# A change to a kernel

A Trainium2 kernel in Tile. Each change is traced through the code before it is run; then its result is given, and at the end why.

## The inputs

The reference program's inputs, by name, type and shape:

~~~text
x: float32 [128, 128, 128, 1]
L0_tok_w1: float32 [8, 8, 1, 64]
L0_tok_g1: float32 [64]
L0_tok_b1: float32 [64]
L0_tok_m1: float32 [64]
L0_tok_v1: float32 [64]
L0_tok_w2: float32 [4, 4, 64, 256]
L0_tok_g2: float32 [256]
L0_tok_b2: float32 [256]
L0_tok_m2: float32 [256]
L0_tok_v2: float32 [256]
L0_attn_Wq: float32 [256, 256]
L0_attn_Wk: float32 [256, 256]
L0_attn_Wv: float32 [256, 256]
L0_attn_w_mlp: float32 [32]
L0_attn_b_mlp: float32 [1]
L0_ffn_norm_w: float32 [256]
L0_ffn_router_w: float32 [4, 256]
L0_ffn_router_b: float32 [4]
L0_ffn_qkv_w: float32 [4, 192, 64]
L0_ffn_proj_w: float32 [4, 64, 64]
L0_ffn_proj_b: float32 [4, 64]
L0_ffn_out_w: float32 [256, 256]
L1_attn_Wq: float32 [256, 256]
L1_attn_bq: float32 [256]
L1_attn_Wk: float32 [256, 256]
L1_attn_bk: float32 [256]
L1_attn_Wv: float32 [256, 256]
L1_attn_bv: float32 [256]
L1_ffn_gate_w: float32 [256, 8]
L1_ffn_gate_b: float32 [8]
L1_ffn_w1: float32 [8, 256, 1024]
L1_ffn_b1: float32 [8, 1024]
L1_ffn_w2: float32 [8, 1024, 256]
L1_ffn_b2: float32 [8, 256]
~~~

## The kernel

This version passes the check below. Parts that the changes do not touch are left out, as marked.

~~~python
from contextlib import ExitStack
import numpy as np
import concourse.bass as bass
import concourse.tile as tile
from concourse import mybir
from concourse.bass_types import dram_disjoint_views
from concourse.masks import make_identity
from concourse._compat import with_exitstack
F32 = mybir.dt.float32
I32 = mybir.dt.int32
AF = mybir.ActivationFunctionType
ALU = mybir.AluOpType
AX = mybir.AxisListType
PSUM = bass.MemoryType.PSUM
DRAM = bass.MemoryType.DRAM
P = 128
B = 128
T = 64
D = 256
LN_EPS = 1e-5
BN_EPS = 1e-3
E, CAP, F = 8, 1280, 1024
# ... lines 23 to 29 left out
        self.ident = const.tile([P, P], F32, name="ident")
        make_identity(nc, self.ident)
        self.nhalf = const.tile([P, T], F32, name="nhalf")
# ... lines 33 to 39 left out
def bcast(ap, axis, n):
    v = ap.unsqueeze(axis)
    shape = list(v.shape)
    shape[axis] = n
    return v.to_broadcast(shape)
def tokenizer(c, x, w1, bn1, w2, bn2):
    tc, nc, h2 = c.tc, c.nc, c.h2
    N = B // 2
    with (
# ... lines 49 to 54 left out
        tc.tile_pool(name="tp2", bufs=3, space=PSUM) as ps2,
    ):
        rows = {}
        def load(r, eng=nc.sync):
            rows[r] = xt = xp.tile([P, 8, B], F32, tag="xt", name="xt")
            eng.dma_start(xt, x[r])
# ... lines 61 to 96 left out
                pa = ps1.tile([P, 4, B], F32, tag="pa", name="pa")
# ... lines 98 to 211 left out
def relu_attention(c, wqkv, wmlp, bmlp):
    tc, nc, h2 = c.tc, c.nc, c.h2
    NB = 16
    NP = NB // 2
    with (
        tc.tile_pool(name="aw", bufs=1) as wp,
        tc.tile_pool(name="an", bufs=2) as np_,
        tc.tile_pool(name="ab", bufs=2) as bp,
        tc.tile_pool(name="aat", bufs=1) as atp,
        tc.tile_pool(name="amv", bufs=3) as mvp,
        tc.tile_pool(name="amg", bufs=5) as mgp,
        tc.tile_pool(name="ama", bufs=3) as map_,
        tc.tile_pool(name="ae", bufs=2) as ep,
        tc.tile_pool(name="aps", bufs=2, space=PSUM) as pss,
        tc.tile_pool(name="apc", bufs=2, space=PSUM) as psc,
        tc.tile_pool(name="apq", bufs=3, space=PSUM) as psq,
        tc.tile_pool(name="apt", bufs=1, space=PSUM) as pst,
    ):
# ... lines 230 to 250 left out
                    self.mv = np_.tile([P, NP, 2], F32, tag="mv", name="mv")
# ... lines 252 to 256 left out
                    self.rs = np_.tile([P, NP], F32, tag="rs", name="rs")
# ... lines 258 to 277 left out
            def transpose(self, i):
                if i == 0:
                    self.xT = bp.tile([P, 2, NP, P], F32, tag="xT", name="xT")
                self.ps["x", i] = pt = psq.tile([P, 2, 2, P], F32, tag="pq", name="pt")
                for fc in range(2):
                    for n in range(2):
                        nc.tensor.transpose(
                            pt[:, fc, n], self.xn[:, 2 * i + n, fc * P : fc * P + P], c.ident
                        )
            def transposed(self, i, vector=False):
                copy = nc.vector.tensor_copy if vector else nc.scalar.copy
                copy(self.xT[:, :, 2 * i : 2 * i + 2], self.ps.pop(("x", i)))
# ... lines 290 to 304 left out
            def values(self, i):
                self.ps["v", i] = pv = psq.tile([P, 2, D], F32, tag="pq", name="pv")
                for j in range(2):
                    for fi in range(2):
                        nc.tensor.matmul(
                            pv[:, j],
                            self.xT[:, fi, 2 * i + j],
                            w[:, fi, 2 * D : 3 * D],
                            start=(fi == 0),
                            stop=(fi == 1),
                        )
# ... lines 316 to 375 left out
            def added(self, i):
                hv = h2[:, self.p0 + 2 * i : self.p0 + 2 * i + 2].rearrange("p n (d g) -> p n d g", g=8)
                pt = self.ps.pop(("h", i))
                nc.vector.tensor_add(hv, hv, pt.rearrange("p n (g d) -> p n d g", d=32))
        class Chunk:
# ... lines 381 to 385 left out
            def begin(self):
                self.sc = pss.tile([P, 8, T], F32, tag="sc", name="sc")
                nc.tensor.matmul(self.sc, c.ident, bcast(self.blk.kb, 1, 8), start=True, stop=False)
# ... lines 389 to 432 left out
            def transpose(self):
                self.pt = pt = pst.tile([P, 8, 64], F32, tag="pt", name="pt")
                rows = c.ident.rearrange("p (a b r) -> p b a r", b=2, r=32)
                for j in range(8):
                    for par in range(2):
                        nc.tensor.matmul(
                            pt[par * 64 : par * 64 + 64, j], self.e[:, j], rows[:, par], start=True, stop=True
                        )
            def transposed(self):
                blk, q0 = self.blk, self.q0
                if q0 == 0:
                    blk.at = atp.tile([P, 64, T], F32, tag="at", name="at")
                nc.scalar.copy(blk.at[:, :, q0 : q0 + 8], self.pt.rearrange("p q c -> p c q"))
        blocks = [Block(b0) for b0 in range(0, B, NB)]
        work = {}
        def at(n, place, *steps):
            work.setdefault((n, place), []).extend(steps)
# ... lines 450 to 608 left out
def expert_attention(c, hd, normw, wr, br, wqkv, wvT, wproj, bproj, wout):
    tc, nc, h2 = c.tc, c.nc, c.h2
    SCALE = float(1.0 / np.sqrt(np.float32(32)))
    NP = B // 2
    NB = 4
    with (
        tc.tile_pool(name="fw", bufs=1) as wp,
        tc.tile_pool(name="fb", bufs=3) as bp,
        tc.tile_pool(name="fn", bufs=2) as np_,
        tc.tile_pool(name="fv", bufs=3) as vp,
        tc.tile_pool(name="fe", bufs=4) as ep,
        tc.tile_pool(name="fps", bufs=2, space=PSUM) as pss,
        tc.tile_pool(name="fpq", bufs=4, space=PSUM) as psq,
    ):
# ... lines 623 to 633 left out
        wv = wp.tile([32, 8, 64], F32, name="wv")
# ... lines 635 to 641 left out
        one = wp.tile([P, NB], F32, name="one")
# ... lines 643 to 657 left out
        pb = psq.tile([4, D], F32, tag="pq", name="pb")
        for fc in range(2):
# ... lines 660 to 669 left out
        class Block:
            def __init__(self, p0):
                self.p0, self.gT = p0, gTs[p0 // NB % 3]
            def statistics(self, n0):
                if n0 == 0:
                    self.mv = np_.tile([P, NB, 2], F32, tag="mv", name="mv")
# ... lines 676 to 679 left out
            def factors(self):
                self.rs = rs = np_.tile([P, NB], F32, tag="rs", name="rs")
                self.ra = ra = np_.tile([P, NB], F32, tag="ra", name="ra")
                self.mr = mr = np_.tile([P, NB], F32, tag="mr", name="mr")
                mean, var = self.mv[:, :, 0], self.mv[:, :, 1]
# ... lines 685 to 702 left out
            def transpose(self, fc):
                self.pt = psq.tile([P, NB, P], F32, tag="pq", name="ptx")
                for n in range(NB):
                    nc.tensor.transpose(self.pt[:, n], self.xn[:, n, fc * P : fc * P + P], c.ident)
            def transposed(self, fc):
                if fc == 0:
                    self.xT = bp.tile([P, 2, NB, P], F32, tag="xT", name="xT")
                nc.scalar.activation(self.xT[:, fc], self.pt, AF.Copy, scale=nw[:, fc : fc + 1])
            def logits(self):
                self.pg = pg = psq.tile([P, NB, 4], F32, tag="pq", name="pg")
# ... lines 713 to 728 left out
            def gates(self):
                nc.gpsimd.tensor_mul(self.gate, self.gate, bcast(self.gm, 2, 4))
# ... lines 731 to 733 left out
            def gates_transposed(self):
                nc.scalar.copy(self.gT[0 : 4 * NB, :], self.pgt)
        class Pair:
            def __init__(self, p, blk):
# ... lines 738 to 740 left out
                self.qk = vp.tile([P, 4, 2, 2, P], F32, tag="qk", name="qk", bufs=2)
                self.v = vp.tile([P, 4, 2, D], F32, tag="v", name="v")
            def queries_keys(self, fc):
# ... lines 744 to 754 left out
            def values(self, fc):
# ... lines 756 to 767 left out
                for par in range(2):
                    copy = nc.scalar.copy if fc == 0 else nc.vector.tensor_copy
                    copy(self.v[:, 2 * fc + par], pv[par])
            def scores(self):
# ... lines 772 to 801 left out
            def transposed(self, x):
                e = self.e.pop(x)
                self.pT[x] = pT = ep.tile([P, 2, 4, P], F32, tag="pT", name="pT")
                for h in range(2):
                    pt = psq.tile([P, 4, P], F32, tag="pq", name="pt")
                    for cq in range(4):
                        i = h * 8 + cq * 2
                        nc.tensor.transpose(
                            pt[:, cq, :], e[:, i : i + 2, :].rearrange("p e s -> p (e s)"), c.ident
                        )
                    nc.scalar.copy(pT[:, h], pt)
            def mixed(self):
# ... lines 814 to 828 left out
            def output(self):
                p = self.p
                po = psq.tile([P, D], F32, tag="pq", name="po")
# ... lines 832 to 842 left out
        def at(n, place, f, *a):
            key = (n, place) if n >= 0 else "first"
            work.setdefault(key, []).append(lambda: f(*a))
# ... lines 846 to 867 left out
        with tc.manual_schedule():
# ... lines 869 to 872 left out
            for p in range(NP):
# ... lines 874 to 896 left out
                if old:
                    old.mixed()
                if new:
                    new.values(0)
                    new.values(1)
                if old:
                    old.output()
                do((p, "PE"))
                old, cur = cur, new
            for x in range(2):
                old.transposed(x)
            old.mixed()
# ... lines 909 to 916 stand in the diff
        tc.tile_pool(name="lg", bufs=2) as gp,
        tc.tile_pool(name="lh", bufs=1) as hp,
        tc.tile_pool(name="lpp", bufs=3, space=PSUM) as psp,
        tc.tile_pool(name="lpt", bufs=2, space=PSUM) as pst,
        tc.tile_pool(name="lps", bufs=1, space=PSUM) as pss,
        tc.tile_pool(name="lpo", bufs=2, space=PSUM) as pso,
    ):
        w = wp.tile([P, 2, 2 * D], F32, name="w")
        nc.scalar.dma_start(w, wqk.rearrange("(c p) n -> p c n", p=P))
        wvs = wp.tile([P, 2, D], F32, name="wvs")
        nc.scalar.dma_start(wvs, wv.rearrange("(c p) n -> p c n", p=P))
        bs = wp.tile([P, 2 * D], F32, name="bs")
# ... lines 929 to 941 stand in the diff
            nc.gpsimd.memset(share[hh * 64 : hh * 64 + 64, hh * 64 : hh * 64 + 64], 1.0 / 64)
        class Group:
            def __init__(self, g):
                self.g = g
            def load(self):
                g = self.g
                self.x = gp.tile([P, NG, D], F32, tag="x", name="x", bufs=4)
# ... lines 949 to 966 stand in the diff
                )
            def transpose(self):
                self.xT = xT = gp.tile([P, 2, NG, B], F32, tag="xT", name="xT", bufs=5)
                for fc in range(2):
                    pt = pst.tile([P, NG, B], F32, tag="pt", name="pt")
                    for j in range(NG):
                        nc.tensor.transpose(pt[:, j, :], self.x[:, j, fc * P : fc * P + P], c.ident)
                    nc.scalar.copy(xT[:, fc], pt)
        class Heads:
            def __init__(self, n, groups):
                self.n, self.groups = n, groups
            def begin(self):
# ... lines 979 to 985 stand in the diff
            def queries_keys(self, i):
                self.pq = pq = psp.tile([P, 2 * D], F32, tag="pp", name="pq")
                for fc in range(2):
                    nc.tensor.matmul(pq, self.features(i, fc), w[:, fc], start=(fc == 0), stop=(fc == 1))
            def queries_keys_kept(self, i):
                o = self.qk.rearrange("p s d (t g) -> p (s d) t g", g=8)[:, :, i, :]
                nc.vector.tensor_add(
                    o, self.pq.rearrange("p (d g) -> p d g", g=8), bs.rearrange("p (d g) -> p d g", g=8)
                )
            def values(self, j):
                if j == 0:
                    self.v = hp.tile([P, 32, P], F32, tag="v", name="v")
# ... lines 998 to 1003 left out
                nc.scalar.copy(
                    self.v[:, :, j * 16 : j * 16 + 16].rearrange("p d (t g) -> p d t g", g=8),
                    pv.rearrange("p t (d g) -> p d t g", g=8),
                )
            def values_transposed(self, k):
                if k == 0:
                    self.vT = hp.tile([P, 32, B], F32, tag="vT", name="vT")
# ... lines 1011 to 1019 stand in the diff
                    nc.vector.tensor_max(self.m, self.q[:, 0:8], self.q[:, 8:16])
                elif n < 3:
                    nc.vector.tensor_max(self.m, self.m, self.q[:, 8 * n + 8 : 8 * n + 16])
# ... lines 1023 to 1028 stand in the diff
                self.mc = hp.tile([P, 1], F32, tag="mc", name="mc")
                self.dg = hp.tile([P, P], F32, tag="dg", name="dg")
                nc.vector.tensor_reduce(self.mc, pm, AX.X, ALU.max)
                nc.vector.tensor_scalar_mul(self.dg, c.ident, self.mc)
            def spread(self):
                self.pb = pss.tile([P, P], F32, tag="ps", name="pb")
                nc.tensor.matmul(self.pb, ones, self.dg, start=True, stop=True)
            def q_less(self, n):
                x = self.q[:, 8 * n : 8 * n + 8]
                nc.vector.tensor_sub(x, x, bcast(self.pb, 1, 8))
            def q_exp(self, n):
                x = self.q[:, 16 * n : 16 * n + 16]
                nc.scalar.activation(x, x, AF.Exp)
            def k_max(self, hh):
                if hh == 0:
                    self.ks = hp.tile([P, 2, 32], F32, tag="ks", name="ks")
                nc.vector.tensor_reduce(self.ks[:, hh], self.k[:, :, hh * 64 : hh * 64 + 64], AX.X, ALU.max)
            def k_less(self, hh, n):
                x = self.k[:, 16 * n : 16 * n + 16, hh * 64 : hh * 64 + 64]
                nc.gpsimd.tensor_sub(x, x, bcast(self.ks[:, hh, 16 * n : 16 * n + 16], 2, 64))
            def k_exp(self, hh):
                x = self.k[:, :, hh * 64 : hh * 64 + 64]
                nc.scalar.activation(x, x, AF.Exp)
            def k_sum(self, hh):
# ... lines 1053 to 1065 stand in the diff
                        )
            def scores_kept(self):
                self.am = hp.tile([P, 64], F32, tag="am", name="am")
                nc.vector.tensor_copy(self.am, self.pa)
            def scores_sums(self):
                pr = pss.tile([P, 64], F32, tag="ps", name="pr")
                nc.tensor.matmul(pr, share, self.am, start=True, stop=True)
                rq = hp.tile([P, 64], F32, tag="rq", name="rq")
                nc.vector.reciprocal(rq, pr)
                nc.vector.tensor_mul(self.am, self.am, rq)
            def mixed(self, k):
                pool, tag = (psp, "pp") if self.n == 3 and k % 2 else (pso, "po")
                self.po = [pool.tile([P, 8, 64], F32, tag=tag, name="po") for hh in range(2)]
                for d in range(8):
                    for hh in range(2):
                        r = slice(hh * 64, hh * 64 + 64)
                        nc.tensor.matmul(
                            self.po[hh][:, d, :], self.vT[r, 8 * k + d, :], self.am[r, :], start=True, stop=True
                        )
            def added(self, k):
                for hh in range(2):
                    f = hh * 32 + 8 * k
                    o = self.h[:, :, f : f + 8]
                    nc.vector.tensor_add(o, o, self.po[hh].rearrange("p d n -> p n d"))
            def written(self):
                for y in (hx, out):
                    nc.sync.dma_start(y[:, :, self.n * 64 : self.n * 64 + 64], self.h)
# ... lines 1093 to 1164 stand in the diff
                y.statistics(i)
                if i == 3:
                    y.factors()
            if g + 1 < 16:
                y = groups[g + 1]
                y.normal(i)
                if i == 3:
                    y.transpose()
            if i == 3 and g + 5 < 16:
                groups[g + 5].load()
        with tc.manual_schedule():
            for g in range(4):
                groups[g].load()
            for g in range(3):
                for i in range(NG):
                    groups[g].statistics(i)
                groups[g].factors()
                if g == 0:
                    for i in range(NG):
# ... lines 1184 to 1217 stand in the diff
        self.wsum = gp.tile([P, E], F32, name="wsum")
        with c.tc.tile_pool(name="gw", bufs=1, space=PSUM) as gpp:
            pw = gpp.tile([P, E], F32, name="pw")
            for fc in range(2):
                nc.tensor.matmul(pw, self.ones, wgs[:, fc, :], start=(fc == 0), stop=(fc == 1))
            nc.vector.tensor_copy(self.wsum, pw)
        def steps(name, pattern, shape, base=0, rows=0):
            t = gp.tile(shape, F32, name=name)
# ... lines 1226 to 1229 left out
        self.ten = steps("ten", [[-1, E]], [P, E], base=E)
# ... lines 1231 to 1234 left out
        self.before = gp.tile([P, P], F32, name="before")
# ... lines 1236 to 1239 left out
        self.one = gp.tile([P, T], F32, name="one")
# ... lines 1241 to 1251 left out
def route(c, k, gfd):
    tc, nc = c.tc, c.nc
    with (
        tc.tile_pool(name="mg", bufs=1) as gp,
        tc.tile_pool(name="mn", bufs=2) as np_,
        tc.tile_pool(name="mgp", bufs=1, space=PSUM) as gpp,
    ):
        def g8(name):
            return gp.tile([P, T, E], F32, name=name)
        def g1(name):
            return gp.tile([P, T], F32, name=name)
        pb, oh, cs, dev, sq = g8("pb"), g8("oh"), g8("cs"), g8("dev"), g8("sq")
        mean, rs, var, m, gf, pos = (g1(n) for n in ("mean", "rs", "var", "m", "gf", "pos"))
        parts = k.sth.rearrange("p t n (s k) -> p t (n s) k", k=3)
        nc.vector.tensor_reduce(mean, parts[:, :, :, 1], AX.X, ALU.add)
        nc.vector.tensor_scalar_mul(mean, mean, 1.0 / 8)
        nc.vector.tensor_sub(dev, parts[:, :, :, 1], bcast(mean, 2, 8))
        nc.vector.tensor_mul(sq, dev, dev)
        nc.vector.tensor_reduce(m, sq, AX.X, ALU.add)
        nc.vector.tensor_reduce(var, parts[:, :, :, 2], AX.X, ALU.add)
        nc.vector.tensor_scalar(m, m, 1.0 / 8, LN_EPS, ALU.mult, ALU.add)
# ... lines 1273 to 1288 stand in the diff
        nc.vector.tensor_sub(pb, pb, bcast(m, 2, E))
        nc.scalar.activation(sq, pb, AF.Exp)
        nc.vector.scalar_tensor_tensor(oh, pb, 0.0, bcast(k.ten, 1, T), ALU.is_ge, ALU.mult)
        nc.vector.tensor_reduce(m, oh, AX.X, ALU.max)
        nc.vector.tensor_tensor(oh, bcast(k.ten, 1, T), bcast(m, 2, E), ALU.is_equal)
        for e in range(E):
            nc.vector.tensor_tensor_scan(cs[:, :, e], k.one, oh[:, :, e], 0.0, ALU.mult, ALU.add)
        pp = gpp.tile([P, 2, E], F32, name="pp")
        nc.tensor.matmul(pp[:, 0], k.before, cs[:, T - 1, :], start=True, stop=True)
        nc.tensor.matmul(pp[:, 1], k.ones, cs[:, T - 1, :], start=True, stop=True)
        nc.vector.tensor_reduce(gf, sq, AX.X, ALU.add)
# ... lines 1300 to 1302 left out
        full = gp.tile([P, NF, E], F32, name="full")
        nblk, end, first = (gp.tile([P, E], F32, name=n) for n in ("nblk", "end", "first"))
        past = gp.tile([P, NBLK, E], F32, name="past")
        be = gp.tile([P, NBLK + 1], F32, name="be")
        nc.vector.tensor_tensor(full, bcast(pp[:, 1], 1, NF), bcast(k.step, 2, E), ALU.is_gt)
        nc.vector.tensor_reduce(nblk, full.rearrange("p n e -> p e n"), AX.X, ALU.add)
        nc.vector.tensor_tensor_scan(end, k.one[:, 0:E], nblk, 0.0, ALU.mult, ALU.add)
# ... lines 1310 to 1316 left out
        row = gp.tile([P, 3, T], I32, name="row")
        at = gp.tile([P, 2, T], F32, name="at")
# ... lines 1319 to 1323 left out
        NQ = 8
        for t0 in range(0, T, T // NQ):
            ts = slice(t0, t0 + T // NQ)
# ... lines 1327 to 1351 left out
def experts(c, hx, gfd, out, w1, w2, b2):
# ... lines 1353 to 1357 left out
    with (
        tc.tile_pool(name="ew", bufs=1) as wp,
        tc.tile_pool(name="ex", bufs=2) as xp,
        tc.tile_pool(name="ept", bufs=2, space=PSUM) as pst,
        tc.tile_pool(name="eph", bufs=3, space=PSUM) as psh,
        tc.tile_pool(name="epo", bufs=3, space=PSUM) as pso,
        ExitStack() as nest,
    ):
        def ring(n, shape, name):
            return [wp.tile(shape, F32, name=f"{name}{i}") for i in range(n)]
# ... lines 1368 to 1375 left out
        class Block:
# ... lines 1377 to 1381 left out
            def load(self):
# ... lines 1383 to 1407 left out
            def moments(self):
                st = xp.tile([P, 2, 6], F32, tag="st", name="st")
                for r in range(2):
                    nc.vector.bn_stats(st[:, r, :], self.g[:, r, :])
                for r in range(2):
                    nc.vector.bn_aggr(self.mv[:, r, :], st[:, r, :])
                rs = self.mv[:, :, 1]
                nc.gpsimd.tensor_scalar_add(rs, rs, LN_EPS)
                nc.gpsimd.tensor_tensor(rs, rs, c.nhalf[:, 0:2], ALU.pow)
# ... lines 1417 to 1426 left out
            def transpose(self):
                pt = pst.tile([P, 2, 2, P], F32, tag="pt", name="pt")
                for r in range(2):
                    for fc in range(2):
                        nc.tensor.transpose(
                            pt[:, fc, r, :], self.xn[:, r, fc * P : fc * P + P], c.ident
                        )
                nc.vector.tensor_copy(self.xt, pt.rearrange("p c r n -> p c (r n)"))
            def hidden(self):
                self.hT = xp.tile([P, 8, BLK], F32, tag="hT", name="hT")
                for f in range(0, 8, 2):
# ... lines 1438 to 1444 left out
                    for j in range(2):
                        nc.scalar.activation(
# ... lines 1447 to 1449 left out
                            bias=self.w1[:, 2 * F + f + j : 2 * F + f + j + 1],
                        )
            def outcome(self):
                y = xp.tile([P, 2, D], F32, tag="y", name="y")
                for r in range(2):
                    po = pso.tile([P, D], F32, tag="po", name="po")
# ... lines 1456 to 1510 left out
def vit_tower(ctx: ExitStack, tc: tile.TileContext, a, out):
    const = ctx.enter_context(tc.tile_pool(name="const", bufs=1))
    dram = ctx.enter_context(tc.tile_pool(name="dram", bufs=1, space=DRAM))
    c = Ctx(tc, const)
    hd = dram.tile([B, T, D], F32, name="hd")
    hx = dram.tile([B, T, D], F32, name="hx")
    gfd = dram.tile([B * T, 1], F32, name="gfd")
    with tc.tile_pool(name="stream", bufs=1) as sp:
        c.h2 = sp.tile([P, B // 2, D], F32, name="h2")
        tokenizer(c, a["x"], a["w1"], a["bn1"], a["w2"], a["bn2"])
        relu_attention(c, a["wqkv0"], a["wmlp"], a["bmlp"])
        expert_attention(
            c, hd, a["normw"], a["wr"], a["br"], a["wqkvf"], a["wvf"], a["wproj"], a["bproj"], a["wout"]
        )
# ... lines 1525 to 1531 stand in the diff
    o = {}
    x = i["x"].reshape(B // 2, 2, 16, 8, 8, 2, 8)
    x = x.transpose(2, 5, 3, 6, 4, 1, 0).reshape(16, 2, 64, 8, B)
    ev, od = x[:, :, :, 0::2], x[:, :, :, 1::2]
    x = [np.concatenate(y, axis=2) for y in ((ev[:, 0], od[:, 0]), (od[:, 1], ev[:, 1]))]
    o["x"] = np.concatenate(x, axis=1)
    o["w1"] = i["L0_tok_w1"].reshape(64, 64)
    o["bn1"] = np.stack([i[f"L0_tok_{k}1"] for k in "gbmv"], axis=1)
    w2 = i["L0_tok_w2"].reshape(4, 4, 64, 8, 2, 8, 2).transpose(0, 1, 2, 4, 6, 3, 5).reshape(4, 4, 64, D)
    o["w2"] = np.stack([w2[:, 1::-1], w2[:, 3:1:-1]]).reshape(2, 4, P, D)
    bn2 = np.stack([i[f"L0_tok_{k}2"] for k in "gbmv"], axis=0)
    o["bn2"] = bn2.reshape(4, 8, 2, 8, 2).transpose(1, 3, 0, 2, 4).reshape(64, 4, 4)
    q, k, v = (i[f"L0_attn_W{n}"].T for n in "qkv")
    v = v.reshape(D, 32, 8).transpose(0, 2, 1).reshape(D, D)
    o["wqkv0"] = np.concatenate([q, k, v], axis=1)
    o["wmlp"] = i["L0_attn_w_mlp"].reshape(32, 1)
    o["bmlp"] = i["L0_attn_b_mlp"]
    o["normw"] = i["L0_ffn_norm_w"].reshape(2, P).T
    o["wr"] = i["L0_ffn_router_w"].T
    o["br"] = i["L0_ffn_router_b"]
    w = i["L0_ffn_qkv_w"].reshape(4, 3, 64, 64)
    o["wqkvf"] = w[:, :2].transpose(3, 1, 0, 2).reshape(64, 512)
    o["wvf"] = w[:, 2].reshape(8, 32, 64).transpose(1, 0, 2)
    o["wproj"] = i["L0_ffn_proj_w"].reshape(4, 64, 2, 32).transpose(3, 0, 2, 1).reshape(32, 8, 64)
    o["bproj"] = i["L0_ffn_proj_b"].T
    o["wout"] = i["L0_ffn_out_w"].T
    q, k, v = (i[f"L1_attn_W{n}"].T.reshape(D, 8, 32).transpose(0, 2, 1).reshape(D, D) for n in "qkv")
    o["wqk1"], o["wv1"] = np.concatenate([q, k], axis=1), v
# ... lines 1560 to 1565 stand in the diff
    o["we2"] = i["L1_ffn_w2"].reshape(8, 8, P, D).transpose(0, 2, 1, 3).reshape(8, P, 8 * D)
    o["be2"] = i["L1_ffn_b2"]
    return {k: np.ascontiguousarray(v) for k, v in o.items()}
def kernel(**inputs):
    import concourse.bacc as bacc
    from concourse.bass_utils import run_bass_kernel_spmd
    nc = bacc.Bacc("TRN2", target_bir_lowering=False, num_devices=1)
# ... lines 1573 to 1577 left out
    out = nc.dram_tensor("out", (B, T, D), F32, kind="ExternalOutput").ap()
# ... lines 1579 to 1582 left out
~~~

## The check

Each version is built for the chip and then run in the instruction-level simulator with its race detector on. The run must end, and the outputs must be finite and agree with the reference within bounds. A version can fail by a data race, a semaphore race, a deadlock, NaN or inf, wrong values, a read of memory that it has not written, or a refusal by the build. The simulator fills memory that was never written with NaN and refuses most reads of bytes that still belong to an earlier tile. Tile gives a tile its slot at its first write; tiles of one tag take their slots in the order in which the code first writes them, while other ready work may be reordered; a deadlock over slots is found when the kernel is built.

## Change 1, to the kernel above

~~~diff
--- before.py
+++ after.py
@@ -909,8 +909,9 @@
             do((NP, "ACT"))
             old.output()
         assert not work
-def linear_attention(c, hd, hx, out, lgs, sth, wqk, bqk, wv, bv, wgb):
+def linear_attention(c, hd, hx, out, k, wqk, bqk, wv, bv, wvT, bvT, wgd):
     tc, nc = c.tc, c.nc
+    lgs, sth = k.lgs, k.sth
     NG = 4
     with (
         tc.tile_pool(name="lw", bufs=1) as wp,
@@ -929,13 +930,28 @@
         nc.scalar.dma_start(bs, bqk.partition_broadcast(P))
         bvs = wp.tile([P, 32], F32, name="bvs")
         nc.scalar.dma_start(bvs, bv)
-        wgs = wp.tile([P, 4, 32], F32, name="wgs")
-        nc.gpsimd.memset(wgs, 0.0)
-        for j in range(2):
-            r = slice(j * 64, j * 64 + 64)
-            nc.scalar.dma_start(wgs[r, :, j * E : j * E + E], wgb.rearrange("(p f) e -> f p e", f=64))
-        ones = wp.tile([P, P], F32, name="ones")
-        nc.gpsimd.memset(ones, 1.0)
+        wm = wp.tile([P, 2, 8, 9, E], F32, name="wm")
+        ub = wp.tile([P, 4, E], F32, name="ub")
+        tmp = hp.tile([P, 32 * P], F32, tag="v", name="tmp")
+        nc.sync.dma_start(tmp[0:32, 0 : 8 * D], wvT)
+        nc.sync.dma_start(tmp[0:32, 8 * D : 8 * D + P], bvT)
+        nc.sync.dma_start(tmp[0:32, 9 * D : 9 * D + 64], wgd)
+        wgd = tmp[0:32, 9 * D : 9 * D + 64]
+        for fc in range(2):
+            pw = pst.tile([P, 8, 8, E], F32, tag="pt", name="pw")
+            for g in range(8):
+                o = g * D + fc * P
+                nc.tensor.matmul(pw[:, g].rearrange("p h e -> p (h e)"), tmp[0:32, o : o + P], wgd, start=True, stop=True)
+            nc.vector.tensor_copy(wm[:, fc, :, 0:8].rearrange("p h e g -> p g h e"), pw)
+            nc.vector.tensor_copy(wm[:, fc, :, 8], bcast(k.wgs[:, fc], 1, 8))
+        pw = pso.tile([P, 4, 2, E], F32, tag="po", name="pw")
+        nc.tensor.matmul(
+            pw.rearrange("p n h e -> p (n h e)"), tmp[0:32, 8 * D : 8 * D + P], wgd, start=True, stop=True
+        )
+        for hh in range(2):
+            r = slice(hh * 64, hh * 64 + 64)
+            nc.vector.tensor_copy(ub[r], pw[r, :, hh])
+        ones = k.ones
         share = wp.tile([P, P], F32, name="share")
         nc.gpsimd.memset(share, 0.0)
         for hh in range(2):
@@ -949,18 +965,20 @@
                 nc.sync.dma_start(self.x, hd[:, g * NG : g * NG + NG, :])
             def statistics(self, j):
                 if j == 0:
-                    self.mv = gp.tile([P, NG, 2], F32, tag="mv", name="mv", bufs=4)
+                    self.mv = k.mvs[:, self.g * NG : self.g * NG + NG, :]
                     self.rs = gp.tile([P, NG], F32, tag="rs", name="rs", bufs=4)
+                    self.sd = gp.tile([P, NG], F32, tag="sd", name="sd", bufs=8)
                     self.nb = gp.tile([P, NG], F32, tag="nb", name="nb", bufs=4)
                 st = gp.tile([P, 6], F32, tag="st", name="st")
                 nc.vector.bn_stats(st, self.x[:, j, :])
                 nc.vector.bn_aggr(self.mv[:, j, :], st)
             def factors(self):
                 mean, var = self.mv[:, :, 0], self.mv[:, :, 1]
-                nc.gpsimd.tensor_scalar_add(self.rs, var, LN_EPS)
-                nc.gpsimd.tensor_tensor(self.rs, self.rs, c.nhalf[:, 0:NG], ALU.pow)
+                nc.gpsimd.tensor_scalar_add(self.sd, var, LN_EPS)
+                nc.gpsimd.tensor_tensor(self.rs, self.sd, c.nhalf[:, 0:NG], ALU.pow)
                 nc.gpsimd.tensor_mul(self.nb, mean, self.rs)
                 nc.gpsimd.tensor_sub(self.nb, c.zero[:, 0:NG], self.nb)
+                nc.gpsimd.tensor_mul(self.sd, self.sd, self.rs)
             def normal(self, j):
                 nc.scalar.activation(
                     self.x[:, j], self.x[:, j], AF.Identity, bias=self.nb[:, j : j + 1], scale=self.rs[:, j : j + 1]
@@ -979,7 +997,11 @@
                 self.qk = hp.tile([P, 2, 32, P], F32, tag="qk", name="qk", bufs=2)
                 self.q, self.k = self.qk[:, 0], self.qk[:, 1]
             def load(self):
-                self.h = hp.tile([P, T, 64], F32, tag="h", name="h", bufs=2)
+                if self.n == 3:
+                    h = hp.tile([P, 2, 32, P], F32, tag="qk", name="h3", bufs=2)
+                    self.h = h[:, 0].rearrange("p d n -> p (d n)").rearrange("p (t f) -> p t f", f=64)
+                else:
+                    self.h = hp.tile([P, T, 64], F32, tag="h", name="h")
                 nc.sync.dma_start(self.h, hd[:, :, self.n * 64 : self.n * 64 + 64])
             def features(self, i, fc):
                 return self.groups[i // NG].xT[:, fc, i % NG, :]
@@ -1011,9 +1033,56 @@
                 pt = pst.tile([P, 4, B], F32, tag="pt", name="pt")
                 for j in range(4):
                     nc.tensor.transpose(pt[:, j, :], self.v[:, 4 * k + j, :], c.ident)
+                if self.n == 3 and k % 3 < 2:
+                    nc.vector.tensor_add(self.vT[:, 4 * k : 4 * k + 4], pt, bcast(bvs[:, 4 * k : 4 * k + 4], 2, B))
+                    return
                 for j in range(4):
                     d = 4 * k + j
                     nc.scalar.activation(self.vT[:, d, :], pt[:, j, :], AF.Identity, bias=bvs[:, d : d + 1])
+            def gates(self, q):
+                if q == 0:
+                    self.u = hp.tile([P, E, P], F32, tag="u", name="u", bufs=2)
+                g = self.groups[q]
+                pu = pso.tile([P, NG, 9, E], F32, tag="po", name="pu")
+                for j in range(NG):
+                    for fc in range(2):
+                        nc.tensor.matmul(
+                            pu[:, j].rearrange("p o e -> p (o e)"),
+                            g.xT[:, fc, j, :],
+                            wm[:, fc, 2 * self.n + q // 2].rearrange("p o e -> p (o e)"),
+                            start=(fc == 0),
+                            stop=(fc == 1),
+                        )
+                nc.scalar.copy(
+                    self.u.rearrange("p e (t g) -> p e t g", g=8)[:, :, q * NG : q * NG + NG],
+                    pu[:, :, 0:8].rearrange("p t e g -> p e t g"),
+                )
+                o = lgs[:, :, g.g * NG : g.g * NG + NG].rearrange("p e t -> p t e")
+                b = gp.tile([P, NG, E], F32, tag="b", name="b")
+                nc.vector.tensor_mul(b, pu[:, :, 8], bcast(g.sd, 2, E))
+                nc.vector.tensor_add(o, o, b)
+            def gates_transposed(self, k):
+                if k == 0:
+                    self.uT = hp.tile([P, E, B], F32, tag="uT", name="uT")
+                pt = pst.tile([P, 4, B], F32, tag="pt", name="pt")
+                for j in range(4):
+                    nc.tensor.transpose(pt[:, j, :], self.u[:, 4 * k + j, :], c.ident)
+                if self.n == 3:
+                    nc.vector.tensor_add(
+                        self.uT[:, 4 * k : 4 * k + 4], pt, bcast(ub[:, 3, 4 * k : 4 * k + 4], 2, B)
+                    )
+                    return
+                for j in range(4):
+                    e = 4 * k + j
+                    nc.scalar.activation(
+                        self.uT[:, e, :], pt[:, j, :], AF.Identity, bias=ub[:, self.n, e : e + 1]
+                    )
+            def gates_mixed(self):
+                self.pg = pss.tile([P, E, T], F32, tag="ps", name="pg")
+                for e in range(E):
+                    nc.tensor.matmul(self.pg[:, e, :], self.uT[:, e, :], self.am, start=True, stop=True)
+            def gates_added(self):
+                nc.vector.tensor_add(lgs, lgs, self.pg)
             def largest(self, n):
                 if n == 0:
                     self.m = hp.tile([P, 8, P], F32, tag="m", name="m")
@@ -1023,6 +1092,39 @@
                 else:
                     for s in (4, 2, 1):
                         nc.vector.tensor_max(self.m[:, 0:s], self.m[:, 0:s], self.m[:, s : 2 * s])
+            def largest_of(self, hh):
+                r = slice(hh * 64, hh * 64 + 64)
+                if hh == 0:
+                    self.m = hp.tile([P, 8, P], F32, tag="m", name="m")
+                m = self.m.rearrange("p s n -> p (s n)")[:, hh * 512 : hh * 512 + 512]
+                m = m.rearrange("p (s n) -> p s n", n=64)
+                self.mh = m
+                nc.vector.tensor_max(m, self.q[:, 0:8, r], self.q[:, 8:16, r])
+                for s in (16, 24):
+                    nc.vector.tensor_max(m, m, self.q[:, s : s + 8, r])
+                for s in (4, 2, 1):
+                    nc.vector.tensor_max(m[:, 0:s], m[:, 0:s], m[:, s : 2 * s])
+            def maximum_of(self, hh):
+                pool, tag = (pss, "ps") if hh else (pst, "pt")
+                pm = pool.tile([64, P], F32, tag=tag, name="pm")
+                nc.tensor.transpose(pm, self.mh[:, 0, :], c.ident)
+                self.mc = hp.tile([P, 1], F32, tag="mc", name="mc")
+                self.dg = hp.tile([P, P], F32, tag="dg", name="dg")
+                nc.vector.tensor_reduce(self.mc[0:64], pm, AX.X, ALU.max)
+                nc.vector.tensor_scalar_mul(self.dg[0:64, 0:64], c.ident[0:64, 0:64], self.mc[0:64])
+            def spread_of(self, hh):
+                pool, tag = (pss, "ps") if hh else (pst, "pt")
+                self.pb = pool.tile([P, 64], F32, tag=tag, name="pb")
+                nc.tensor.matmul(self.pb, ones[0:64], self.dg[0:64, 0:64], start=True, stop=True)
+            def q_less_of(self, hh, n):
+                x = self.q[:, 16 * n : 16 * n + 16, hh * 64 : hh * 64 + 64]
+                nc.vector.tensor_sub(x, x, bcast(self.pb, 1, 16))
+            def q_exp_of(self, hh, n):
+                x = self.q[:, 16 * n : 16 * n + 16, hh * 64 : hh * 64 + 64]
+                nc.scalar.activation(x, x, AF.Exp)
+            def k_exp_of(self, hh, n):
+                x = self.k[:, 16 * n : 16 * n + 16, hh * 64 : hh * 64 + 64]
+                nc.scalar.activation(x, x, AF.Exp)
             def maximum(self):
                 pm = pss.tile([P, P], F32, tag="ps", name="pm")
                 nc.tensor.transpose(pm, self.m[:, 0, :], c.ident)
@@ -1053,13 +1155,14 @@
                 nc.vector.tensor_reduce(self.ks[:, hh], self.k[:, :, hh * 64 : hh * 64 + 64], AX.X, ALU.add)
                 nc.vector.reciprocal(self.ks[:, hh], self.ks[:, hh])
             def k_over_sum(self, hh, n):
-                eng = nc.vector if self.n == 3 and hh == 1 else nc.gpsimd
+                eng = nc.vector if (hh, n) == (1, 0) else nc.gpsimd
                 x = self.k[:, 16 * n : 16 * n + 16, hh * 64 : hh * 64 + 64]
                 eng.tensor_mul(x, x, bcast(self.ks[:, hh, 16 * n : 16 * n + 16], 2, 64))
-            def scores(self):
-                self.pa = pss.tile([P, 64], F32, tag="ps", name="pa")
+            def scores(self, heads=(0, 1)):
+                if 0 in heads:
+                    self.pa = pss.tile([P, 64], F32, tag="ps", name="pa")
                 for d in range(32):
-                    for hh in range(2):
+                    for hh in heads:
                         r = slice(hh * 64, hh * 64 + 64)
                         nc.tensor.matmul(
                             self.pa[r, :], self.k[:, d, r], self.q[:, d, r], start=(d == 0), stop=(d == 31)
@@ -1093,72 +1196,113 @@
             def moments(self, n0, n):
                 for i in range(n0, n0 + n):
                     nc.vector.bn_stats(sth[:, i, self.n, :], self.h[:, i, :])
-            def transposed(self, k):
-                pt = pst.tile([P, 4, B], F32, tag="pt", name="pt")
-                for j in range(4):
-                    t = 8 * k + 2 * j
-                    nc.tensor.transpose(
-                        pt[:, j, :], self.h[:, t : t + 2, :].rearrange("p t f -> p (t f)"), c.ident
-                    )
-                hT = hp.tile([P, 4, B], F32, tag=f"hT{k % 4}", name="hT")
-                nc.scalar.copy(hT, pt)
-                if k % 4 == 0:
-                    self.hT = []
-                self.hT.append(hT)
-            def gates(self, x):
-                self.pg = pso.tile([P, 4, B], F32, tag="po", name="pg")
-                for s in range(4):
-                    nc.tensor.matmul(
-                        self.pg[s * 32 : s * 32 + 32].rearrange("p j b -> p (j b)"),
-                        wgs[:, self.n, :],
-                        self.hT[s].rearrange("p j b -> p (j b)"),
-                        start=True,
-                        stop=True,
-                    )
-            def gates_added(self, x):
-                if self.n == 0:
-                    nc.vector.tensor_copy(lgs[:, x], self.pg)
-                else:
-                    nc.vector.tensor_add(lgs[:, x], lgs[:, x], self.pg)
         groups = [Group(g) for g in range(16)]
         heads = [Heads(n, groups[4 * n : 4 * n + 4]) for n in range(4)]
         work = {}
         def at(n, i, f, *a):
             work.setdefault((n, i), []).append(lambda: f(*a))
-        for n, x in enumerate(heads):
+        for n, x in enumerate(heads[0:3]):
             m = n + 1
-            for i in range(3):
-                at(m, i // 2, x.largest, i)
-            at(m, 1, x.largest, 3)
-            at(m, 2, x.maximum)
-            at(m, 2, x.k_max, 0)
-            at(m, 3, x.spread)
-            at(m, 3, x.k_max, 1)
+            if n > 0:
+                y = heads[n - 1]
+                for i in range(4):
+                    at(n + i // 2, (15, 15, 0, 1)[i], y.moments, 16 * i, 16)
+            at(m, 3, x.load)
             for i in range(4):
-                at(m, 3 + i // 2, x.k_less, i // 2, i % 2)
-                at(m, 4 + i // 2, x.q_less, i)
+                at(m, 2 + i // 2, x.largest, i)
+            at(m, 4, x.maximum)
+            at(m, 4, x.k_max, 0)
+            at(m, 5, x.k_less, 0, 0)
+            at(m, 5, x.k_less, 0, 1)
+            at(m, 5, x.spread)
+            at(m, 5, x.k_max, 1)
+            at(m, 6, x.k_less, 1, 0)
+            at(m, 6, x.k_less, 1, 1)
+            for i in range(4):
+                at(m, (5, 6, 6, 7)[i], x.q_less, i)
             for hh in range(2):
-                at(m, 5 + hh, x.k_exp, hh)
-                at(m, 6 + hh, x.q_exp, hh)
-                at(m, 6 + hh, x.k_sum, hh)
-                at(m, 7 + hh, x.k_over_sum, hh, 0)
-                at(m, 7 + hh, x.k_over_sum, hh, 1)
-            for k, i in enumerate((0, 0, 1, 1, 2, 3, 4, 5)):
-                at(m, i + (4 if n == 3 else 0), x.values_transposed, k)
+                at(m, 6 + hh, x.k_exp, hh)
+                at(m, 7 + hh, x.q_exp, hh)
+                at(m, 7 + hh, x.k_sum, hh)
+                at(m, 8 + hh, x.k_over_sum, hh, 1)
+                at(m, 8 + hh, x.k_over_sum, hh, 0)
+            for i, t in enumerate((0, 0, 1, 1, 2, 3, 4, 5)):
+                at(m, t, x.values_transposed, i)
+            for i in range(2):
+                at(m, 8 + i, x.gates_transposed, i)
             at(m, 10, x.scores)
+            if m == 3:
+                at(m, 10, heads[3].k_max, 0)
             at(m, 10, x.scores_kept)
             at(m, 11, x.scores_sums)
-            for k in range(4):
-                at(m, 11 + k, x.mixed, k)
-                at(m, 12 + k, x.added, k)
+            for i in range(4):
+                at(m, 11 + i, x.mixed, i)
+                at(m, 12 + i, x.added, i)
+            at(m, 12, x.gates_mixed)
+            at(m, 13, x.gates_added)
             at(m, 15, x.written)
-            for k in range(8):
-                at(m + 1, 1 + k, x.transposed, k)
-            for k in range(4):
-                at(m + 1, 8 + k, x.moments, 16 * k, 16)
-            for k in range(2):
-                at(m + 1, 4 + 4 * k, x.gates, k)
-                at(m + 1, 5 + 4 * k, x.gates_added, k)
+        x = heads[3]
+        at(3, 9, x.largest_of, 0)
+        at(3, 11, x.load)
+        at(3, 11, x.maximum_of, 0)
+        at(3, 12, x.spread_of, 0)
+        for i in range(2):
+            at(3, 11, x.k_less, 0, i)
+            at(3, 12 + i, x.q_less_of, 0, i)
+            at(3, 13, x.k_exp_of, 0, i)
+            at(3, 14, x.q_exp_of, 0, i)
+            at(3, 15, x.k_over_sum, 0, i)
+        at(3, 14, x.k_sum, 0)
+        for n, x in enumerate(heads):
+            for q in range(4):
+                at(n, (1, 5, 9, 15)[q], x.gates, q)
+        def last():
+            x, y = heads[3], heads[2]
+            x.k_max(1)
+            x.values(0)
+            x.k_less(1, 0)
+            x.k_less(1, 1)
+            x.largest_of(1)
+            x.values(1)
+            x.values(2)
+            x.k_exp_of(1, 0)
+            x.maximum_of(1)
+            x.values(3)
+            x.k_exp_of(1, 1)
+            x.spread_of(1)
+            x.q_less_of(1, 0)
+            x.values(4)
+            x.q_exp_of(1, 0)
+            x.q_less_of(1, 1)
+            x.k_sum(1)
+            x.values(5)
+            x.q_exp_of(1, 1)
+            x.k_over_sum(1, 1)
+            x.k_over_sum(1, 0)
+            x.values(6)
+            y.moments(0, 16)
+            x.scores((0,))
+            x.values(7)
+            y.moments(16, 8)
+            x.scores((1,))
+            x.scores_kept()
+            x.gates_transposed(0)
+            x.scores_sums()
+            x.gates_transposed(1)
+            for k_ in range(8):
+                x.values_transposed(k_)
+            x.gates_mixed()
+            x.mixed(0)
+            x.gates_added()
+            y.moments(24, 8)
+            for k_ in range(4):
+                x.added(k_)
+                if k_ < 3:
+                    x.mixed(k_ + 1)
+                    y.moments(32 + 8 * k_, 8)
+            x.written()
+            y.moments(56, 8)
+            x.moments(0, 64)
         def prepare(g, i):
             if g + 3 < 16:
                 y = groups[g + 3]
@@ -1184,34 +1328,28 @@
                         groups[0].normal(i)
                     groups[0].transpose()
             groups[4].load()
-            for n in range(6):
-                x = heads[n] if n < 4 else None
-                if x:
-                    x.begin()
+            for n, x in enumerate(heads):
+                x.begin()
                 for i in range(16):
-                    if x:
-                        x.queries_keys(i)
-                        prepare(4 * n + i // NG, i % NG)
-                        if i == 8:
-                            x.load()
+                    x.queries_keys(i)
+                    prepare(4 * n + i // NG, i % NG)
                     for step in work.pop((n, i), ()):
                         step()
-                    if x:
-                        x.queries_keys_kept(i)
-                        if n < 3 and i in (6, 7, 8, 10, 11, 12, 14, 15):
-                            x.values((6, 7, 8, 10, 11, 12, 14, 15).index(i))
-                    elif n == 4 and i < 4:
-                        heads[3].values(2 * i)
-                        heads[3].values(2 * i + 1)
+                    x.queries_keys_kept(i)
+                    if n < 3 and i in (6, 7, 8, 10, 11, 12, 14, 15):
+                        x.values((6, 7, 8, 10, 11, 12, 14, 15).index(i))
+            last()
         assert not work
 class Routing:
     def __init__(self, c, gp, wg, bg):
         nc = c.nc
-        self.lgs = gp.tile([P, 2, 4, B], F32, name="lgs")
+        self.lgs = gp.tile([P, E, T], F32, name="lgs")
+        nc.gpsimd.memset(self.lgs, 0.0)
+        self.mvs = gp.tile([P, T, 2], F32, name="mvs")
         self.sth = gp.tile([P, T, 4, 6], F32, name="sth")
         self.bgs = gp.tile([P, E], F32, name="bgs")
         nc.sync.dma_start(self.bgs, bg.partition_broadcast(P))
-        wgs = gp.tile([P, 2, E], F32, name="wgs")
+        self.wgs = wgs = gp.tile([P, 2, E], F32, name="wgs")
         nc.sync.dma_start(wgs, wg.rearrange("(c p) e -> p c e", p=P))
         self.ones = gp.tile([P, P], F32, name="ones")
         nc.gpsimd.memset(self.ones, 1.0)
@@ -1273,16 +1411,9 @@
         nc.vector.tensor_scalar_mul(var, var, 1.0 / D)
         nc.vector.tensor_add(var, var, m)
         inverse_root(c, var, rs, m)
-        pl = gpp.tile([P, 2, 4, 4, 32], F32, name="pl")
-        for x in range(2):
-            for j in range(4):
-                nc.tensor.transpose(pl[:, x, j].rearrange("p s n -> p (s n)"), k.lgs[:, x, j, :], c.ident)
+        nc.vector.tensor_sub(mean, mean, k.mvs[:, :, 0])
         nc.vector.tensor_mul(dev, bcast(k.wsum, 1, T), bcast(mean, 2, E))
-        for x in range(2):
-            ts = slice(x * 32, x * 32 + 32)
-            o, i = (y[:, ts, :].rearrange("p (s j n) e -> p j s (n e)", s=4, j=4) for y in (pb, dev))
-            for j in range(4):
-                nc.vector.tensor_sub(o[:, j], pl[:, x, j, :, 0 : 2 * E], i[:, j])
+        nc.vector.tensor_sub(pb, k.lgs.rearrange("p e t -> p t e"), dev)
         nc.vector.tensor_mul(pb, pb, bcast(rs, 2, E))
         nc.vector.tensor_add(pb, pb, bcast(k.bgs, 1, T))
         nc.vector.tensor_reduce(m, pb, AX.X, ALU.max)
@@ -1525,7 +1656,9 @@
     c.tables(ctx.enter_context(tc.tile_pool(name="tables", bufs=1)))
     with tc.tile_pool(name="gate", bufs=1) as gp:
         k = Routing(c, gp, a["wg"], a["bg"])
-        linear_attention(c, hd, hx, out, k.lgs, k.sth, a["wqk1"], a["bqk1"], a["wv1"], a["bv1"], a["wg"])
+        linear_attention(
+            c, hd, hx, out, k, a["wqk1"], a["bqk1"], a["wv1"], a["bv1"], a["wvT1"], a["bvT1"], a["wgd"]
+        )
         route(c, k, gfd)
     experts(c, hx, gfd, out, a["we1"], a["we2"], a["be2"])
 def layout(**i):
@@ -1560,6 +1693,9 @@
     q, k = (i[f"L1_attn_b{n}"].reshape(8, 32).T.reshape(D) for n in "qk")
     o["bqk1"] = np.concatenate([q, k])
     o["bv1"] = np.tile(i["L1_attn_bv"].reshape(8, 32), (16, 1))
+    o["wvT1"] = i["L1_attn_Wv"].reshape(8, 32, D).transpose(1, 0, 2).reshape(32, 8 * D)
+    o["bvT1"] = o["bv1"].T
+    o["wgd"] = i["L1_ffn_gate_w"].reshape(8, 32, E).transpose(1, 0, 2).reshape(32, 8 * E)
     o["wg"], o["bg"] = i["L1_ffn_gate_w"], i["L1_ffn_gate_b"]
     w = i["L1_ffn_w1"].reshape(8, 2, P, F).transpose(0, 2, 1, 3).reshape(8, P, 2 * F)
     o["we1"] = np.concatenate([w, i["L1_ffn_b1"].reshape(8, 8, P).transpose(0, 2, 1)], axis=2)
~~~

### Trace

1. Hunks in order.
- Signature: `k`, `wvT`, `bvT`, `wgd` come in; `lgs`, `sth` are taken from `k`.
- Set-up: new `wm` [P,2,8,9,8], `ub` [P,4,8], `tmp` on tag "v"; three DMAs into `tmp[0:32]`; `pw` on tags "pt" and "po"; `ones = k.ones`.
- `Group`: `mv` becomes a slice of `k.mvs`; new `sd`, bufs=8.
- `Heads.load`: "h" drops to one slot; head 3 takes a "qk" slot.
- New `gates*` (tags "u", "uT", "b", "po", "pt", "ps"); a VectorE path in `values_transposed`.
- New `*_of` steps per half `hh` (tags "m", "mc", "dg", "pt", "ps").
- `k_over_sum` engine choice; `scores(heads)`.
- Old `transposed` and `gates` go; new schedule, `last()`, a loop of 4 heads.
- `Routing`: `lgs` [P,E,T] zeroed, `mvs`, `self.wgs`.
- `route`: `pl` goes; `mean` less `k.mvs`; `layout` adds three arrays.

2. Do the set-up reads stay on written bytes? `wvT` fills columns 0 to 2047, `bvT` 2048 to 2175, `wgd` 2304 to 2367, all on partitions 0 to 31. The matmuls read `o : o + P` with largest o = 7·256+128 = 1920, ending at 2048. `pw` is 8·8·8·4 = 2048 bytes, one bank, eight groups each with `start=True, stop=True`. `wm[:, fc, :, 0:8]` and `wm[:, fc, :, 8]` cover all nine rows. `ub` is written in two partition halves. `tmp` has its last reader before the loop, so `values(0)` at (0,6) gets the "v" slot. Every read has a writer.

3. Is the gate product legal? `pu` is 4·9·8·4 = 1152 bytes, inside one bank. For each j the pair fc = 0, 1 finishes before the next `start=True`, so no open group loses its bits. Does `gates(q)` find `xT` written? `prepare(g, 3)` transposes group g+1: group 4n+1 at step (n,3), read by `gates(1)` at (n,5); group 4n+2 at (n,7), read at (n,9); group 4n+3 at (n,11), read at (n,15). `sd` of group g+3 is written at (g, i=3), well ahead, and eight slots cover the four groups of lead. `tensor_mul(b, pu[:, :, 8], ...)` has one PSUM input. `lgs` is zeroed by `memset` before its first add. Closed by those lines.

4. Slots of "qk", bufs=2. In write order: qk0, qk1, qk2, qk3, then h3 from `at(3, 11, x.load)`. h3 needs the slot of qk2. The last reader of qk2 is `heads[2].scores` at (3,10), one step earlier in program order. The DMA waits on the sync queue for that release, and `scores` needs nothing behind it on that queue. qk3, first written at (3,0), takes the slot of qk1, last read at (2,10). No cycle here.

5. Slot of "h", now single. h0 is loaded at (1,3), added to at (1,12) to (1,15), stored at (1,15). Its `moments`, for n = 1, stand at `at(n + i // 2, (15, 15, 0, 1)[i], ...)`: (1,15) twice, (2,0), (2,1). At (1,15) the list holds `added(3)` and `written` from the n = 0 pass first, then the moments. h1 loads at (2,3), after (2,1). Head 1's moments end at (3,1); h2 loads at (3,3). Head 2's moments run in `last()`: 0–15, 16–23, 24–31, 32–55, 56–63, all 64 tokens. The slot is free at each load.

6. Tag "ps", one bank. For m = 1 to 3: `pm` (m,4), read at once; `pb` (m,5), read by `q_less` at 5, 6, 6, 7; `pa` (m,10), copied at (m,10); `pr` (m,11); `pg` written (m,12), read (m,13). Half 0 of head 3 uses "pt", so it adds nothing here. In `last()`: `pm`, `pb` (readers `q_less_of(1, 0)`, `(1, 1)`), `pa`, `pr`, `pg`, each read before the next is written. `scores((0,))` and `scores((1,))` write partitions 0–63 and 64–127, different quadrants, so the groups are independent. The chain holds.

7. Tag "pt", two banks, in round 3. `pm` at (3,11) is read at once. `pb` at (3,12) is held until `q_less_of(0, 1)` at (3,13). `prepare(14, 3)` at i = 11 transposes group 15 before both; `prepare(15, ·)` transposes nothing. At most two tiles are live.

8. Tag "po", two banks, where `pu` meets `mixed`. `pu` is written at (n,1), (n,5), (n,9), (n,15). `mixed(3)` at (m,14) takes both slots; `added(3)` at (m,15) reads them, and `gates(3)` was appended to (n,15) later, so it follows. In `last()`, `mixed(k_+1)` follows `added(k_)`, alternating with "pp", which has three slots and no live `pq` by then. No wait points backwards.

9. Single-slot tiles of head 3 against head 2. `ks`: `heads[3].k_max(0)` at (3,10), after head 2's last reader at (3,9). `m`: `largest_of(0)` at (3,9), head 2's `m` last read at (3,4). `mc`, `dg`: the half-1 tiles come after `spread_of(0)`. `am`, `vT`, `uT`: head 3 writes them in `last()`, after `mixed(3)` (3,14) and `gates_mixed` (3,12). `u`, bufs=2: u2 is written at (2,1) into the slot of u0, last read at (1,9). `v` of head 3 follows `values_transposed(7)` at (3,5). All ordered.

10. Are half-0 inputs complete? `queries_keys_kept(i)` writes columns 8i to 8i+7, so columns 0–63 are whole after i = 7; `largest_of(0)` reads at step 9. Half 1 is read only in `last()`. `spread_of` contracts over `ones[0:64]` and `dg[0:64, 0:64]`, exactly the part that `maximum_of` wrote. At (3,14) `k_sum(0)` follows both `k_exp_of` of (3,13); `k_over_sum(0, i)` follows at (3,15). The SBUF inputs of these VectorE ops all start at partition 0.

11. Values. `wm` index `2 * self.n + q // 2` is the head: token i = 4q+j lies in half q // 2. `pw[g]` holds Σ_d Wv[g·32+d, f]·Wg[h·32+d, e], stored as `wm[f, h, e, g]`, so `u[e, (t g)]` is the gate projection of `v`. `gates_mixed` contracts all 128 rows with `am`, which sums both heads as the logit needs. `ub[r]` takes head 2n+hh on rows of half hh, and `bvT` is tiled over those rows. The residual part is `pu[:, :, 8]·sd`, with sd = (var+eps)·(var+eps)^-0.5, giving (x − mean_x)·Wg, once per token. `route` subtracts (mean_h − mean_x)·wsum, leaving (h − mean_h)·Wg. `mvs` is written for all 64 tokens by groups 0 to 15. The lines of `values` that write `pv` are left out.

12. SBUF space per partition, linear attention. Added: `wm` 4608, `ub` 128, `u` 8192, `uT` 4096, `mvs` 512, `b` 256, `sd` 128·8 at most: about 18.5 KiB. Removed: one `h` 16384, four `hT` 8192, `wgs` 512, `ones` 512, `lgs` down by 2048: about 27 KiB. The total shrinks. PSUM tags are unchanged at 8 banks.

13. `work` keys: the highest round used is 3, every step index is 0 to 15, so `assert not work` holds.

14. Weighing. No certain fault follows from the printed lines. The riskiest new access is h3 landing in the "qk" slot of head 2, closed by `at(m, 10, x.scores)` standing before `at(3, 11, x.load)`. A slot cycle in omitted lines or a build check remains possible. The version is forecast to pass.

Verdict before the run: it passes the check (chance of passing: 80 in 100).

### Result

The version passed the check. It also gave the right result on a Trainium2 chip.

## Why change 1 passed

A near version failed with a data race:

~~~text
PsumBankConflict: PSUM bank conflict (core 0): PE WRITE(pg_25852) and the earlier PE WRITE(pg_25852) both use PSUM bank 5, partitions 0-31, and nothing orders them: the earlier instruction is PE instruction #15703 and engine PE is only synchronized with PE instructions through #15680. PSUM collision: two Tensor Engine matmuls from different row tiles (stationary operands at SBUF partitions 0 and 64, tiling mode 64x128) write the same PSUM bank quadrant (partitions 0-127 and 0-127) without ordering. The PE array runs different row tiles of one tiling mode concurrently; on trn2 this is NRT error 1004 (PSUM_COLLISION) at 4 or more fp32 columns per matmul and silently wrong sums at 1-2 columns.
[cut]
~~~

From that version to this one:

~~~diff
--- before.py
+++ after.py
@@ -1081,9 +1081,5 @@
                 self.pg = pss.tile([P, E, T], F32, tag="ps", name="pg")
                 for e in range(E):
-                    for hh in range(2):
-                        r = slice(hh * 64, hh * 64 + 64)
-                        nc.tensor.matmul(
-                            self.pg[:, e, :], self.uT[r, e, :], self.am[r, :], start=(hh == 0), stop=(hh == 1)
-                        )
+                    nc.tensor.matmul(self.pg[:, e, :], self.uT[:, e, :], self.am, start=True, stop=True)
             def gates_added(self):
                 nc.vector.tensor_add(lgs, lgs, self.pg)
~~~

The most fragile new place is `gates_mixed`. A logit needs both head halves summed into `pg`, a tile of 8·64·4 = 2048 bytes, one PSUM bank.

The near version summed them with two matmuls per `e`, on `self.uT[r, e, :]` at SBUF partitions 0 and 64, both writing `self.pg[:, e, :]`. The message names that pair: two PE writes of `pg_25852`, bank 5, tiling mode 64x128, with nothing ordering them.

The rule comes from the message and from the Trainium skill, "PSUM — Partial Sum Buffer", which agree: different row tiles of one tiling mode may not write one bank × quadrant at once, and doing so raises error 1004 from 4 fp32 columns up. These writes are 64 columns wide. The near version on a chip: not run.

The passing line is `nc.tensor.matmul(self.pg[:, e, :], self.uT[:, e, :], self.am, start=True, stop=True)`. It contracts all 128 partitions in one instruction, so the array adds both halves and no second row tile exists. Each `e` is a closed group, so the next `start=True` disturbs no partial sum.

`mixed` slices by `r` in the same way and is safe because `self.po[hh]` is a separate tile, and so a separate bank, for each half. `scores` splits `pa` by output partitions, which are column tiles.

The trace in hindsight. Steps 4 to 9 (slot order) and step 11 (values) carried the forecast. Step 11 noted that `gates_mixed` "contracts all 128 rows with `am`", but only as a matter of values. The row-tile conflict that this line avoids was never tested, and step 14 named h3 in the "qk" slot as the riskiest access instead. Step 11 rested on the left-out lines of `values`, as it said. The result settles the doubts of step 14: no slot cycle and no refusal by the build.

To carry over. When a change adds matmuls whose operands are sliced at different SBUF partitions (0 and 64), check that no two of them write the same PSUM bank × quadrant unordered. One contraction over all 128 partitions, or a separate PSUM tile for each row tile, avoids the conflict.
